# A change to a kernel

A Trainium2 kernel in raw Bass. Each change is traced through the code before it is run; then its result is given, and at the end why.

## The inputs

From the reference program:

~~~python
kernel_name = 'mk_flamingo_gated_d2_seqx_r8_8bfa4c'
~~~

The reference program's inputs, by name, type and shape:

~~~text
x: float32 [4, 256, 256]
ctx_512: float32 [4, 256, 64]
g_xattn: float32 [2]
g_ffn: float32 [2]
L0_xattn_W_k: float32 [64, 64]
L0_xattn_b_k: float32 [64]
L0_xattn_ln_gamma: float32 [256]
L0_xattn_ln_beta: float32 [256]
L0_ffn_gate_w: float32 [1024, 256]
L0_ffn_gate_b: float32 [1024]
L0_ffn_val_w: float32 [1024, 256]
L0_ffn_val_b: float32 [1024]
L0_ffn_out_w: float32 [256, 1024]
L0_ffn_out_b: float32 [256]
L1_xattn_Wq: float32 [2048, 256]
L1_xattn_w_kc_q: float32 [16, 128, 192]
L1_xattn_w_kc_kv: float32 [16, 128, 64]
L1_xattn_W_qr: float32 [16, 192, 64]
L1_xattn_W_kr: float32 [16, 64, 64]
L1_xattn_Wo: float32 [256, 2048]
L1_ffn_gating_w: float32 [256, 8]
L1_ffn_w1: float32 [8, 256, 1024]
L1_ffn_b1: float32 [8, 1024]
L1_ffn_w2: float32 [8, 1024, 256]
L1_ffn_b2: float32 [8, 256]
~~~

## The kernel

This version passes the check below. Parts that the changes do not touch are left out, as marked.

~~~python
from contextlib import ExitStack
import numpy as np
import concourse.bass as bass
from concourse import mybir
ALU = mybir.AluOpType
ACT = mybir.ActivationFunctionType
AX = mybir.AxisListType
F32 = mybir.dt.float32
F16 = mybir.dt.float16
BF16 = mybir.dt.bfloat16
U32 = mybir.dt.uint32
P = 128
B, S, D = 4, 256, 256
T = B * S
NT = T // P
TPB = S // P
KC = D // P
DC = 64
FH = 4 * D
NH, HK, DCQ = 16, 128, 192
HALF = DCQ // 2
G = 4
NG = NH // G
QT = G * HALF // P
NGB = B * NG
NHB = B * NH
NE, TOPK, EH = 8, 2, 1024
MH = EH // P
CAP = -(-T * TOPK * 5 // (NE * 4))
SLOTS = NE * CAP
RW = 2 * D + 2 * (1 + NE)
WS = 64.0
MAGIC = 12582912.0
PASSES = ((0, 0), (0, 1), (1, 0))
TURN = (0, 2, 1, 3)
def program(nc, A, out):
    ctx = ExitStack()
    with ctx:
        def sb(name, shape, dt=F32):
            return ctx.enter_context(nc.sbuf_tensor(name, shape, dt))
        def sem(name):
            return ctx.enter_context(nc.semaphore(name))
        def carve(arena, kb):
            at = [0]
            def take(shape, dt=F32):
                n = int(np.prod(shape)) * (4 if dt in (F32, U32) else 2) // 4
                a = arena[:, at[0]:at[0] + n]
                at[0] += n
                assert at[0] <= kb * 256, (at[0], kb)
                if dt != F32:
                    a = a.bitcast(dt)
                if len(shape) == 2:
                    a = a.rearrange("p (a b) -> p a b", a=shape[0])
                if len(shape) == 3:
                    a = a.rearrange("p (a b c) -> p a b c", a=shape[0], b=shape[1])
                return a
            return take
        psum = ctx.enter_context(nc.psum_tensor("psum", [P, 8 * 512], F32))
        bank = [psum[:, 512 * i:512 * i + 512] for i in range(8)]
# ... lines 60 to 62 left out
        identf = sb("identf", [P, P])
        ident16 = sb("ident16", [P, P], F16)
# ... lines 65 to 75 left out
        mhalf = sb("mhalf", [P, NT])
        magic = sb("magic", [P, 1])
        rstd = sb("rstd", [P, NT])
        lp = carve(sb("lp", [P, 74 * 256]), 74)
        yt_f = lp([KC, T])
        yth = yt_f[:, 0, :].bitcast(F16).rearrange("p (a b) -> p a b", a=KC)
        ytl = yt_f[:, 1, :].bitcast(F16).rearrange("p (a b) -> p a b", a=KC)
# ... lines 83 to 86 left out
        tabs = lp([2 * QT * 2 * S])
        cosq, sinq = [tabs[:, i * 2 * QT * S:(i + 1) * 2 * QT * S].rearrange("p (a b) -> p a b", a=QT) for i in range(2)]
        kvt = [lp([T], F16) for _ in range(2)]
        kvr = [lp([NT, DC], F16) for _ in range(2)]
        lw = sb("lw", [P, 34 * 256])
        se = sb("se", [P, 69 * 256])
        w0 = carve(lw, 34)
# ... lines 94 to 118 left out
        qT = w1([2, D], BF16)
        fo = w1([D])
        w2 = carve(lw, 34)
        raw = w2([2, 512])
        t1 = w2([2, 512])
        t2 = w2([2, 512])
        rope = w2([QT, 512])
        qz = [w2([2, 512], F16) for _ in range(2)]
        e_sb = w2([2, 512])
        at = [w2([2, 512], F16) for _ in range(2)]
        cxn = w2([512])
        ct = [w2([512], F16) for _ in range(2)]
        kvdup = raw.rearrange("p a b -> p (a b)").rearrange("p (t j d) -> p t j d", t=NT, j=2)
        nmax = sb("nmax", [P, 2, TPB])
        esum = sb("esum", [P, 2, TPB, G])
        rsum = sb("rsum", [P, 2, TPB, G])
        kcos = sb("kcos", [P, TPB, DC])
        ksin = sb("ksin", [P, TPB, DC])
        s1 = carve(se, 69)
# ... lines 138 to 168 left out
        rows = rows_w.bitcast(F16).rearrange("p (t c) -> p t c", t=NT)
# ... lines 170 to 172 left out
        yt4 = s3([KC, S])
# ... lines 174 to 185 left out
        gwt = sb("gwt", [P, KC, NE])
        trib = sb("trib", [P, P], BF16)
        onesb = sb("onesb", [P, P], BF16)
# ... lines 189 to 212 left out
        buf_d = nc.dram_tensor("dispatch", (SLOTS + P, RW // 2), U32).ap()
# ... lines 214 to 233 left out
        v_kr, p_kr, a_kr, v_krl = sem("v_kr"), sem("p_kr"), sem("a_kr"), sem("v_krl")
        p_qb, v_t1, v_t2, g_rope = sem("p_qb"), sem("v_t1"), sem("v_t2"), sem("g_rope")
        p_qz, a_qz, v_qz = sem("p_qz"), sem("a_qz"), sem("v_qz")
        p_sc, v_max, a_exp, p_at, a_at, v_at, p_cx = (sem("p_sc"), sem("v_max"), sem("a_exp"), sem("p_at"),
                                                     sem("a_at"), sem("v_at"), sem("p_cx"))
        v_norm, p_ct, a_ct, v_ct, p_out = sem("v_norm"), sem("p_ct"), sem("a_ct"), sem("v_ct"), sem("p_out")
        v_y3, g_row, p_yT3, a_yT3, p_lg = sem("v_y3"), sem("g_row"), sem("p_yT3"), sem("a_yT3"), sem("p_lg")
        v_el, a_el, v_oh, p_pos, v_idx, v_meta = sem("v_el"), sem("a_el"), sem("v_oh"), sem("p_pos"), sem("v_idx"), sem("v_meta")
# ... lines 242 to 244 left out
        UD = 5 * FH // 8
        NCONST = 16 * 14
        KB = 3 * NG + NH // 2
        NSET = KB + 8
# ... lines 249 to 257 left out
            return bk, st, [m[:, :, :, g * G * HALF + 2 * P:(g + 1) * G * HALF] for m in m1]
        def tiles_at(n):
            g, h = n // G, n % G
            return [c for c in {2: [QT * (g + 2)], 3: [QT * (g + 2) + 1, QT * (g + 2) + 2]}.get(h, []) if c < QT * NGB]
        def routed(n, at):
            return [n // NH - 1] if n >= NH and n % NH == at else []
        def tile_bank(c):
            return bank[(0, 1, 0)[c % QT]]
        def pair_of(b):
            return slice(TPB * b, TPB * b + TPB)
        block = ctx.enter_context(nc.Block())
# ... lines 269 to 330 left out
        def _(pool):
            chain = [0]
            def link(ins):
                chain[0] += 1
                ins.then_inc(c_pool, 1)
                pool.wait_ge(c_pool, chain[0])
# ... lines 337 to 341 left out
            def inv_std(a, b, stat, src, ve, dst, eps):
                link(nc.gpsimd.tensor_scalar(ve[:, a:b], src[:, a:b, 1], eps, None, ALU.add))
                nc.gpsimd.tensor_tensor(dst[:, a:b], ve[:, a:b], mhalf[:, a:b], ALU.pow).then_inc(stat, 1)
# ... lines 345 to 359 left out
            def set_low(u):
                pool.wait_ge(a_set, u + 1)
                _, src, dst = unit(u)
                nc.gpsimd.tensor_tensor(dst[1], src, dst[0], ALU.subtract).then_inc(g_set, 1)
# ... lines 364 to 369 left out
            def rows_std(b):
                pool.wait_ge(s_stat, 3 + b)
                inv_std(TPB * b, TPB * b + TPB, s_rstd, mv, vareps, rstd, 1e-5)
# ... lines 373 to 381 left out
            def rotate(c):
                pool.wait_ge(v_t2, 2 * c + 2)
                pool.wait_ge(v_t1, c + 1)
                if c >= QT:
                    pool.wait_ge(p_qz, c // QT)
                nc.gpsimd.tensor_tensor(rope[:, c % QT, :], t1[:, c % 2, :], t2[:, c % 2, :], ALU.add)\
                    .then_inc(g_rope, 1)
            def route_std(b):
                pool.wait_ge(s_stat, 3 + B + b)
                inv_std(TPB * b, TPB * b + TPB, s_rstd, mv, vareps, rstd, 1e-5)
            def route_rows(b):
                for t in (TPB * b, TPB * b + 1):
                    pool.wait_ge(v_y3, t + 1)
                    link(nc.gpsimd.tensor_copy(rows[:, t, 0:D], y_sb[:, t, :]))
                    nc.gpsimd.tensor_tensor(rows[:, t, D:2 * D], y_sb[:, t, :], rows[:, t, 0:D], ALU.subtract)\
                        .then_inc(g_row, 1)
            def route_out(b):
                pool.wait_ge(v_idx, b + 1)
                pool.wait_ge(g_row, TPB * (b + 1))
                if b == 0:
                    pool.wait_ge(d_zero, 16 * (SLOTS // (2 * CAP)))
                for i in range(TPB * TOPK * b, TPB * TOPK * (b + 1)):
                    nc.gpsimd.indirect_dma_start(
                        out=buf_d[:, :], out_offset=bass.IndirectOffsetOnAxis(ap=scat[:, i:i + 1], axis=0),
                        in_=rows_u[:, i // TOPK, :], in_offset=None).then_inc(d_scat, 16)
            for c in range(2 * QT):
                rotate(c)
            for n in range(NHB):
                for c in tiles_at(n):
                    rotate(c)
                for b in routed(n, 3):
                    route_std(b)
                for b in routed(n, 4):
                    route_rows(b)
                for b in routed(n, 13):
                    route_out(b)
            route_std(B - 1)
            route_rows(B - 1)
            route_out(B - 1)
            def add_rows(e, i):
                k = 3 * e + i
                w = min(P, CAP - P * i)
                pool.wait_ge(v_oe, k + 1)
                if k == 0:
                    pool.wait_ge(d_out, 16 * B)
# ... lines 427 to 444 left out
        def _(act):
            A_ = nc.scalar.activation
# ... lines 447 to 527 left out
                A_(yth[:, :, b * S:(b + 1) * S], bank[b % 2][:, :].rearrange("p (a b) -> p a b", a=KC), ACT.Copy)\
                    .then_inc(a_yT2, 1)
            act.wait_ge(v_kr, 2)
            A_(kvr[0], kvdup[:, :, 0, :], ACT.Copy).then_inc(a_kr, 1)
            for i in range(2):
                act.wait_ge(p_kr, i + 1)
                A_(kvt[0][:, 512 * i:512 * i + 512], bank[2 + i][:, :], ACT.Copy).then_inc(a_kr, 1)
            def qz_high(g):
                act.wait_ge(p_qz, g + 1)
                if g >= 2:
                    act.wait_ge(p_sc, G * (g - 1))
                A_(qz[0][:, g % 2, :].rearrange("p (a b) -> p a b", a=2), qz_ps, ACT.Copy).then_inc(a_qz, 1)
            def exps(n):
                g, h = n // G, n % G
                act.wait_ge(v_max, n + 1)
                if n >= 2:
                    act.wait_ge(p_at, n - 1)
                if h == 0 and g >= 2:
                    act.wait_ge(v_norm, g - 1)
                for st in range(TPB):
                    A_(e_sb[:, n % 2, st * S:(st + 1) * S], bank[3 + n % 2][:, st * S:(st + 1) * S], ACT.Exp,
                       bias=nmax[:, n % 2, st:st + 1], accum_out=esum[:, g % 2, st, TURN[h]:TURN[h] + 1]).then_inc(a_exp, 1)
            def at_high(n):
                act.wait_ge(p_at, n + 1)
                if n >= 2:
                    act.wait_ge(p_cx, n - 1)
                A_(at[0][:, n % 2, :], bank[5][:, :], ACT.Copy).then_inc(a_at, 1)
            def ct_high(g):
                act.wait_ge(p_ct, g + 1)
                if g >= 1:
                    act.wait_ge(p_out, g)
                A_(ct[0], bank[2][:, :], ACT.Copy).then_inc(a_ct, 1)
            def split_high(k):
                e, q = k // 4, k % 4
                act.wait_ge(d_e, 32 * (e + 1))
                if e >= 2:
                    act.wait_ge(p_oe, 3 * (e - 1))
                A_(we[q // 2][0][:, e % 2, (q % 2) * EH:(q % 2 + 1) * EH],
                   eraw[:, q // 2, (q % 2) * EH:(q % 2 + 1) * EH], ACT.Copy, scale=WS).then_inc(a_we, 1)
            def route_turned(b):
                act.wait_ge(p_yT3, b + 1)
                if b >= 1:
                    act.wait_ge(p_lg, b)
                A_(yt4, bank[0][:, :].rearrange("p (a b) -> p a b", a=KC), ACT.Copy).then_inc(a_yT3, 1)
            def route_exp(b):
                act.wait_ge(v_el, b + 1)
                A_(el[:, pair_of(b), :], el[:, pair_of(b), :], ACT.Exp).then_inc(a_el, 1)
            qz_high(0)
            exps(0)
            for n in range(NHB):
                g, h = n // G, n % G
                at_high(n)
                if n + 1 < NHB:
                    exps(n + 1)
                if h == 1 and g + 1 < NGB:
                    qz_high(g + 1)
                if h == 2 and g >= 1:
                    ct_high(g - 1)
                if n in (24, 28, 32, 36):
                    split_high((n - 24) // 4)
                for b in routed(n, 5):
                    route_turned(b)
                for b in routed(n, 10):
                    route_exp(b)
# ... lines 592 to 612 left out
        def _(dve):
            V = nc.vector
            chain = [0]
            def link(ins):
                chain[0] += 1
                ins.then_inc(c_dve, 1)
                dve.wait_ge(c_dve, chain[0])
            def normed(t, sig):
                V.tensor_scalar(y_sb[:, t, :], x_sb[:, t, :], mv[:, t, 0:1], rstd[:, t:t + 1],
                                ALU.subtract, ALU.mult).then_inc(sig, 1)
# ... lines 623 to 772 left out
            for j in range(2):
                V.tensor_copy(kt[:, :, j, :], ctx_n[:, :, :]).then_inc(v_kr, 1)
            norm_rows(B - 1)
            for b in range(B):
                dve.wait_ge(a_yT2, b + 1)
                V.tensor_tensor(ytl[:, :, b * S:(b + 1) * S], bank[b % 2][:, :].rearrange("p (a b) -> p a b", a=KC),
                                yth[:, :, b * S:(b + 1) * S], ALU.subtract).then_inc(v_yT2, 1)
            dve.wait_ge(a_kr, 1)
            V.tensor_tensor(kvr[1], kt[:, :, 0, :], kvr[0], ALU.subtract).then_inc(v_krl, 1)
            for i in range(2):
                dve.wait_ge(a_kr, i + 2)
                V.tensor_tensor(kvt[1][:, 512 * i:512 * i + 512], bank[2 + i][:, :],
                                kvt[0][:, 512 * i:512 * i + 512], ALU.subtract).then_inc(v_krl, 1)
            V.tensor_scalar(tgx1[:, :], tgx[:, 1:2], 1.0 / WS, None, ALU.mult)
            dve.wait_ge(d_t, 32)
            dve.wait_ge(v_krl, 3)
            def turn(c):
                dve.wait_ge(p_qb, c + 1)
                if c >= 2:
                    dve.wait_ge(g_rope, c - 1)
                r = tile_bank(c).rearrange("p (h s) -> p h s", h=2)
                sn = sinq[:, c % QT, :].rearrange("p (h s) -> p h s", h=2)
                o = t2[:, c % 2, :].rearrange("p (h s) -> p h s", h=2)
                V.tensor_tensor(o[:, 0, :], r[:, 1, :], sn[:, 0, :], ALU.mult).then_inc(v_t2, 1)
                V.tensor_tensor(o[:, 1, :], r[:, 0, :], sn[:, 1, :], ALU.mult).then_inc(v_t2, 1)
                V.tensor_tensor(t1[:, c % 2, :], tile_bank(c)[:, :], cosq[:, c % QT, :], ALU.mult).then_inc(v_t1, 1)
            def qz_low(g):
                dve.wait_ge(a_qz, g + 1)
                hi, lo = [q[:, g % 2, :].rearrange("p (a b) -> p a b", a=2) for q in qz]
                V.tensor_tensor(lo, qz_ps, hi, ALU.subtract).then_inc(v_qz, 1)
            def maxima(n):
                dve.wait_ge(p_sc, n + 1)
                if n >= 2:
                    dve.wait_ge(a_exp, TPB * (n - 1))
                V.tensor_reduce(nmax[:, n % 2, :], bank[3 + n % 2][:, :].rearrange("p (a b) -> p a b", a=TPB),
                                AX.X, ALU.max, negate=True).then_inc(v_max, 1)
            def at_low(n):
                dve.wait_ge(a_at, n + 1)
                V.tensor_tensor(at[1][:, n % 2, :], bank[5][:, :], at[0][:, n % 2, :], ALU.subtract).then_inc(v_at, 1)
            def norm(g):
                dve.wait_ge(a_exp, TPB * G * (g + 1))
                rs = rsum[:, g % 2].rearrange("p a b -> p (a b)")
                link(V.reciprocal(rs, esum[:, g % 2].rearrange("p a b -> p (a b)")))
                dve.wait_ge(p_cx, G * (g + 1))
                if g >= 1:
                    dve.wait_ge(p_ct, g)
                V.tensor_tensor(cxn.rearrange("p (a b) -> p a b", b=DC),
                                bank[6][:, :].rearrange("p (a b) -> p a b", b=DC),
                                rs.unsqueeze(2).broadcast_to([P, TPB * G, DC]), ALU.mult).then_inc(v_norm, 1)
            def ct_low(g):
                dve.wait_ge(a_ct, g + 1)
                V.tensor_tensor(ct[1], bank[2][:, :], ct[0], ALU.subtract).then_inc(v_ct, 1)
            def update(b):
                dve.wait_ge(p_out, NG * (b + 1))
                ts = slice(TPB * b, TPB * b + TPB)
                V.scalar_tensor_tensor(x_sb[:, ts, :], bank[7][:, :].rearrange("p (a b) -> p a b", a=TPB), tgx1[:, 0:1],
# ... lines 829 to 835 left out
            def route_stats(b):
                dve.wait_ge(s_upd, 2 * NT + b + 1)
                stats_of(b)
# ... lines 839 to 842 left out
            def route_logits(b):
                ts = pair_of(b)
                dve.wait_ge(p_lg, b + 1)
                lg = bank[0][:, 0:TPB * NE].rearrange("p (a b) -> p a b", a=TPB)
                link(V.tensor_reduce(mx[:, ts], lg, AX.X, ALU.max))
                V.tensor_tensor(el[:, ts, :], lg, mx[:, ts].unsqueeze(2).broadcast_to([P, TPB, NE]), ALU.subtract)\
                    .then_inc(v_el, 1)
# ... lines 850 to 880 left out
            def route_place(b):
                ts = pair_of(b)
                js = slice(TPB * TOPK * b, TPB * TOPK * (b + 1))
                dve.wait_ge(p_pos, b + 1)
                cnt = bank[0][:, 0:TPB * NE].rearrange("p (a b) -> p a b", a=TPB)
                for k in range(TOPK):
                    ins = V.tensor_tensor(pr[:, ts, k, :], cnt, oh[:, ts, k, :], ALU.mult)
                link(ins)
# ... lines 889 to 893 left out
                                            ALU.subtract, ALU.mult))
                V.tensor_scalar(scat[:, js], sl2[:, ts, :].rearrange("p a b -> p (a b)"), spare[:, 0:1], None, ALU.add)\
                    .then_inc(v_idx, 1)
            for g in range(2):
                for c in range(QT * g, QT * g + QT):
                    turn(c)
                if g == 0:
                    qz_low(0)
            maxima(0)
            maxima(1)
            for n in range(NHB):
                g, h = n // G, n % G
                if n % 2 == 1 and n + 1 < NHB:
                    maxima(n + 1)
                at_low(n)
                if h == 0 and g >= 1:
                    norm(g - 1)
                if n % 2 == 1 and n + 2 < NHB:
                    maxima(n + 2)
                for c in tiles_at(n):
                    turn(c)
                if h == 1 and g + 1 < NGB:
                    qz_low(g + 1)
                if h == 2 and g >= 1:
                    ct_low(g - 1)
                if h == 3 and g >= 1 and g % NG == 0:
# ... lines 920 to 980 left out
        def _(pe):
            M = nc.tensor.matmul
            TR = nc.tensor.transpose
# ... lines 984 to 1129 left out
            def queries(c):
                g, t = c // QT, c % QT
                b, col = g // NG, (g % NG) * G * HALF + t * P
                if c == 0:
                    pe.wait_ge(v_yT2, B)
                    pe.wait_ge(g_set, KB)
                if t == 1 and g >= 1:
                    pe.wait_ge(v_qz, g)
                if t == 0 and c >= 1:
                    pe.wait_ge(v_t1, c)
                if t == 2:
                    pe.wait_ge(v_t1, c - 1)
                for half in range(2):
                    n = 0
                    for a, w in PASSES:
                        for kc in range(KC):
                            ins = M(tile_bank(c)[:, half * S:(half + 1) * S], m1[w][:, kc, half, col:col + P],
                                    (yth, ytl)[a][:, kc, b * S:(b + 1) * S], start=(n == 0), stop=(n == 5))
                            n += 1
                ins.then_inc(p_qb, 1)
            def latent(g):
                pe.wait_ge(g_rope, QT * (g + 1))
                if g == 0:
                    pe.wait_ge(a_set, NSET)
                    pe.wait_ge(v_krl, 3)
                if g >= 1:
                    pe.wait_ge(v_qz, g)
                if g >= 3:
                    pe.wait_ge(v_ct, g - 2)
                x, y = bank[1], bank[2]
                for half in range(2):
                    z = zp[:, (g % NG) * 2 + half, :]
                    cols = slice(half * S, (half + 1) * S)
                    for t, po in ((0, 0), (1, DC)):
                        M(x[po:po + DC, 0:S], z[0:DC, t * DC:(t + 1) * DC], rope[0:DC, t, cols],
                          start=(half == 0), stop=False, skip_group_check=True)
                        M(y[po:po + DC, 0:S], z[DC:P, t * DC:(t + 1) * DC], rope[DC:P, t, cols],
                          start=(half == 0), stop=False, skip_group_check=True)
                for half in range(2):
                    z = zp[:, (g % NG) * 2 + half, :]
                    cols = slice(half * S, (half + 1) * S)
                    M(x[:, 0:S], z[0:DC, P:2 * P], rope[0:DC, 2, cols], start=False, stop=(half == 1),
                      skip_group_check=True)
                    ins = M(y[:, 0:S], z[DC:P, P:2 * P], rope[DC:P, 2, cols], start=False, stop=(half == 1),
                            skip_group_check=True)
                ins.then_inc(p_qz, 1)
            def scores(p):
                g, pair = p // 2, p % 2
                b = g // NG
                if pair == 0:
                    pe.wait_ge(v_qz, g + 1)
                if p >= 1:
                    pe.wait_ge(a_exp, TPB * 2 * p)
                for st in range(TPB):
                    col = pair * S + st * P
                    for i, (a, w) in enumerate(PASSES):
                        done = st == TPB - 1 and i == 2
                        top = M(bank[3][:, st * S:(st + 1) * S], qz[a][0:DC, g % 2, col:col + P],
                                kvt[w][0:DC, b * S:(b + 1) * S], start=(i == 0), stop=(i == 2))
                        if done:
                            top.then_inc(p_sc, 1)
                        low = M(bank[4][:, st * S:(st + 1) * S], qz[a][DC:P, g % 2, col:col + P],
                                kvt[w][DC:P, b * S:(b + 1) * S], start=(i == 0), stop=(i == 2))
                        if done:
                            low.then_inc(p_sc, 1)
            def turn_scores(n):
                pe.wait_ge(a_exp, TPB * (n + 1))
                if n >= 1:
                    pe.wait_ge(v_at, n)
                for st in range(TPB):
                    for lt in range(TPB):
                        ins = TR(bank[5][:, lt * S + st * P:lt * S + (st + 1) * P],
                                 e_sb[:, n % 2, st * S + lt * P:st * S + (lt + 1) * P], identf[:, :])
                ins.then_inc(p_at, 1)
            def context(n):
                g, h, b = n // G, n % G, n // NH
                at64 = TURN[h] * DC
                pe.wait_ge(v_at, n + 1)
                if h == 0 and g >= 1:
                    pe.wait_ge(v_norm, g)
                for st in range(TPB):
                    k = 0
                    for lt in range(TPB):
                        for a, w in PASSES:
                            ins = M(bank[6][:, st * S + at64:st * S + at64 + DC],
                                    at[a][:, n % 2, lt * S + st * P:lt * S + (st + 1) * P],
                                    kvr[w][:, TPB * b + lt, :], start=(k == 0), stop=(k == 5))
                            k += 1
                ins.then_inc(p_cx, 1)
            def turn_context(g):
                pe.wait_ge(v_norm, g + 1)
                pe.wait_ge(v_qz, min(g + 3, NGB))
                for st in range(TPB):
                    for pair in range(2):
                        ins = TR(bank[2][:, pair * S + st * P:pair * S + (st + 1) * P],
                                 cxn[:, st * S + pair * P:st * S + (pair + 1) * P], identf[:, :])
                ins.then_inc(p_ct, 1)
            def project(g):
                b = g // NG
                pe.wait_ge(v_ct, g + 1)
                if g % NG == 0 and b >= 1:
                    pe.wait_ge(s_upd, 2 * NT + b)
                for pair in range(2):
                    for a, w in PASSES:
                        for st in range(TPB):
                            first = g % NG == 0 and pair == 0 and (a, w) == (0, 0)
                            last = g % NG == NG - 1 and pair == 1 and (a, w) == PASSES[-1]
                            ins = M(bank[7][:, st * S:(st + 1) * S], ct[a][:, pair * S + st * P:pair * S + (st + 1) * P],
                                    nn[w][:, 2 * (g % NG) + pair, :], start=(first and st == 0), stop=last,
                                    skip_group_check=True)
                ins.then_inc(p_out, 1)
            def route_turn(b):
                pe.wait_ge(v_y3, TPB * (b + 1))
                pe.wait_ge(v_t1, min(QT * (NG * (b + 1) + 3), QT * NGB))
                for it in range(TPB):
                    for kc in range(KC):
                        ins = TR(bank[0][:, kc * S + it * P:kc * S + (it + 1) * P],
                                 y_sb[:, TPB * b + it, kc * P:(kc + 1) * P], identf[:, :])
                ins.then_inc(p_yT3, 1)
            def route_logits(b):
                pe.wait_ge(a_yT3, b + 1)
                pe.wait_ge(v_t1, min(QT * (NG * (b + 1) + 4), QT * NGB))
                for t in range(TPB):
                    for kc in range(KC):
                        ins = M(bank[0][:, t * NE:(t + 1) * NE], yt4[:, kc, t * P:(t + 1) * P], gwt[:, kc, :],
                                start=(kc == 0), stop=(kc == KC - 1))
                ins.then_inc(p_lg, 1)
            def route_count(b):
                pe.wait_ge(v_oh, b + 1)
                pe.wait_ge(v_t1, min(QT * (NG * (b + 1) + 5), QT * NGB))
                oh2 = ohs[:, :, :].rearrange("p a b -> p (a b)")
                t0 = TPB * b
                M(bank[0][:, 0:TPB * NE], trib[:, :], oh2[:, t0 * NE:(t0 + TPB) * NE], start=True, stop=False,
                  skip_group_check=True)
                for j in range(t0):
                    M(bank[0][:, 0:TPB * NE], onesb[:, :], oh2[:, j * NE:(j + TPB) * NE], start=False, stop=False,
                      skip_group_check=True)
                M(bank[0][:, NE:2 * NE], onesb[:, :], oh2[:, 0:NE], start=False, stop=True,
                  skip_group_check=True).then_inc(p_pos, 1)
            for g in range(2):
                for c in range(QT * g, QT * g + QT):
                    queries(c)
                if g == 0:
                    latent(0)
            scores(0)
            for n in range(NHB):
                g, h = n // G, n % G
                if n % 2 == 1 and n + 1 < NHB:
                    scores((n + 1) // 2)
                turn_scores(n)
                if n >= 1:
                    context(n - 1)
                for b in routed(n, 6):
                    pe.wait_ge(a_yT3, b + 1)
                for b in routed(n, 10):
                    pe.wait_ge(v_el, b + 1)
                for b in routed(n, 14):
                    pe.wait_ge(v_idx, b + 1)
                for c in tiles_at(n):
                    queries(c)
                if h == 1 and g + 1 < NGB:
                    latent(g + 1)
                if h == 2 and g >= 1:
                    turn_context(g - 1)
                if h == 3 and g >= 1:
                    project(g - 1)
                for b in routed(n, 5):
                    route_turn(b)
                for b in routed(n, 8):
                    route_logits(b)
                for b in routed(n, 12):
                    route_count(b)
            context(NHB - 1)
            turn_context(NGB - 1)
# ... lines 1304 to 1353 left out
def tables():
# ... lines 1355 to 1361 left out
    at = np.concatenate([np.arange(2 * P) % DC, DC + np.arange(P) % (HALF - DC)])
    both = [np.stack([t[:, at].T, t[:, at + HALF].T], axis=1) for t in (cos, sin)]
    cosq, sinq = [(b.reshape(QT, P, 2 * S).transpose(1, 0, 2) / np.float32(WS)).astype(np.float32) for b in both]
    ks, kc = rot(S, DC)
# ... lines 1366 to 1370 left out
    return {
# ... lines 1372 to 1374 left out
        "iota8": np.tile(np.arange(NE, dtype=np.float32), (P, 1)),
    }
def kernel(**inputs):
# ... lines 1378 to 1383 left out
        for hh in range(G):
# ... lines 1385 to 1407 left out
    for name, v in arrays.items():
        v = np.ascontiguousarray(v)
        feeds[f"in_{name}"] = v
        aps[name] = nc.dram_tensor(f"in_{name}", v.shape, mybir.dt.from_np(v.dtype), kind="ExternalInput").ap()
    out = nc.dram_tensor("out_x", (T + CAP, D), F32, kind="ExternalOutput").ap()
# ... lines 1413 to 1416 left out
~~~

## The check

Each version is built for the chip and then run in the instruction-level simulator with its race detector on. The run must end, and the outputs must be finite and agree with the reference within bounds. A version can fail by a data race, a semaphore race, a deadlock, NaN or inf, wrong values, a read of memory that it has not written, or a refusal by the build. The simulator fills memory that was never written with NaN and refuses most reads of bytes that still belong to an earlier tile.

## Change 1, to the kernel above

~~~diff
--- before.py
+++ after.py
@@ -33,6 +33,7 @@
 MAGIC = 12582912.0
 PASSES = ((0, 0), (0, 1), (1, 0))
 TURN = (0, 2, 1, 3)
+DA = DC + 1
 def program(nc, A, out):
     ctx = ExitStack()
     with ctx:
@@ -76,7 +77,7 @@
         mhalf = sb("mhalf", [P, NT])
         magic = sb("magic", [P, 1])
         rstd = sb("rstd", [P, NT])
-        lp = carve(sb("lp", [P, 74 * 256]), 74)
+        lp = carve(sb("lp", [P, 75 * 256]), 75)
         yt_f = lp([KC, T])
         yth = yt_f[:, 0, :].bitcast(F16).rearrange("p (a b) -> p a b", a=KC)
         ytl = yt_f[:, 1, :].bitcast(F16).rearrange("p (a b) -> p a b", a=KC)
@@ -87,7 +88,7 @@
         tabs = lp([2 * QT * 2 * S])
         cosq, sinq = [tabs[:, i * 2 * QT * S:(i + 1) * 2 * QT * S].rearrange("p (a b) -> p a b", a=QT) for i in range(2)]
         kvt = [lp([T], F16) for _ in range(2)]
-        kvr = [lp([NT, DC], F16) for _ in range(2)]
+        kvr = [lp([NT, DC + 2], F16) for _ in range(2)]
         lw = sb("lw", [P, 34 * 256])
         se = sb("se", [P, 69 * 256])
         w0 = carve(lw, 34)
@@ -119,19 +120,19 @@
         qT = w1([2, D], BF16)
         fo = w1([D])
         w2 = carve(lw, 34)
-        raw = w2([2, 512])
+        raw = w2([1024])
         t1 = w2([2, 512])
         t2 = w2([2, 512])
         rope = w2([QT, 512])
         qz = [w2([2, 512], F16) for _ in range(2)]
         e_sb = w2([2, 512])
-        at = [w2([2, 512], F16) for _ in range(2)]
+        at_lo = w2([4, 512], F16)
+        at = [raw.bitcast(F16).rearrange("p (a b) -> p a b", a=4), at_lo]
         cxn = w2([512])
         ct = [w2([512], F16) for _ in range(2)]
-        kvdup = raw.rearrange("p a b -> p (a b)").rearrange("p (t j d) -> p t j d", t=NT, j=2)
-        nmax = sb("nmax", [P, 2, TPB])
-        esum = sb("esum", [P, 2, TPB, G])
-        rsum = sb("rsum", [P, 2, TPB, G])
+        kvdup = raw.rearrange("p (t j d) -> p t j d", t=NT, j=2)
+        nmax = sb("nmax", [P, 2, 2, TPB], F16)
+        rsum = sb("rsum", [P, 2, TPB * G])
         kcos = sb("kcos", [P, TPB, DC])
         ksin = sb("ksin", [P, TPB, DC])
         s1 = carve(se, 69)
@@ -234,8 +235,8 @@
         v_kr, p_kr, a_kr, v_krl = sem("v_kr"), sem("p_kr"), sem("a_kr"), sem("v_krl")
         p_qb, v_t1, v_t2, g_rope = sem("p_qb"), sem("v_t1"), sem("v_t2"), sem("g_rope")
         p_qz, a_qz, v_qz = sem("p_qz"), sem("a_qz"), sem("v_qz")
-        p_sc, v_max, a_exp, p_at, a_at, v_at, p_cx = (sem("p_sc"), sem("v_max"), sem("a_exp"), sem("p_at"),
-                                                     sem("a_at"), sem("v_at"), sem("p_cx"))
+        p_sc, v_max, p_st, a_exp, a_at, g_at, p_cx = (sem("p_sc"), sem("v_max"), sem("p_st"), sem("a_exp"),
+                                                     sem("a_at"), sem("g_at"), sem("p_cx"))
         v_norm, p_ct, a_ct, v_ct, p_out = sem("v_norm"), sem("p_ct"), sem("a_ct"), sem("v_ct"), sem("p_out")
         v_y3, g_row, p_yT3, a_yT3, p_lg = sem("v_y3"), sem("g_row"), sem("p_yT3"), sem("a_yT3"), sem("p_lg")
         v_el, a_el, v_oh, p_pos, v_idx, v_meta = sem("v_el"), sem("a_el"), sem("v_oh"), sem("p_pos"), sem("v_idx"), sem("v_meta")
@@ -258,11 +259,13 @@
             return bk, st, [m[:, :, :, g * G * HALF + 2 * P:(g + 1) * G * HALF] for m in m1]
         def tiles_at(n):
             g, h = n // G, n % G
-            return [c for c in {2: [QT * (g + 2)], 3: [QT * (g + 2) + 1, QT * (g + 2) + 2]}.get(h, []) if c < QT * NGB]
+            return [c for c in ([QT * (g + 2) + h] if h < QT else []) if c < QT * NGB]
         def routed(n, at):
             return [n // NH - 1] if n >= NH and n % NH == at else []
         def tile_bank(c):
-            return bank[(0, 1, 0)[c % QT]]
+            return bank[7] if c < 2 * QT and c % 2 == 1 else bank[0]
+        def score_bank(k):
+            return bank[3 + k % 3]
         def pair_of(b):
             return slice(TPB * b, TPB * b + TPB)
         block = ctx.enter_context(nc.Block())
@@ -404,16 +407,26 @@
                     nc.gpsimd.indirect_dma_start(
                         out=buf_d[:, :], out_offset=bass.IndirectOffsetOnAxis(ap=scat[:, i:i + 1], axis=0),
                         in_=rows_u[:, i // TOPK, :], in_offset=None).then_inc(d_scat, 16)
+            def at_low(n):
+                pool.wait_ge(a_at, n + 1)
+                if n >= 4:
+                    pool.wait_ge(p_cx, n - 3)
+                nc.gpsimd.tensor_tensor(at[1][:, n % 4, :], e_sb[:, n % 2, :], at[0][:, n % 4, :], ALU.subtract)\
+                    .then_inc(g_at, 1)
             for c in range(2 * QT):
                 rotate(c)
+            at_low(0)
+            at_low(1)
             for n in range(NHB):
+                if n + 2 < NHB:
+                    at_low(n + 2)
                 for c in tiles_at(n):
                     rotate(c)
                 for b in routed(n, 3):
                     route_std(b)
                 for b in routed(n, 4):
                     route_rows(b)
-                for b in routed(n, 13):
+                for b in routed(n, 14):
                     route_out(b)
             route_std(B - 1)
             route_rows(B - 1)
@@ -528,30 +541,27 @@
                 A_(yth[:, :, b * S:(b + 1) * S], bank[b % 2][:, :].rearrange("p (a b) -> p a b", a=KC), ACT.Copy)\
                     .then_inc(a_yT2, 1)
             act.wait_ge(v_kr, 2)
-            A_(kvr[0], kvdup[:, :, 0, :], ACT.Copy).then_inc(a_kr, 1)
+            A_(kvr[0][:, :, 0:DC], kvdup[:, :, 0, :], ACT.Copy).then_inc(a_kr, 1)
             for i in range(2):
                 act.wait_ge(p_kr, i + 1)
                 A_(kvt[0][:, 512 * i:512 * i + 512], bank[2 + i][:, :], ACT.Copy).then_inc(a_kr, 1)
             def qz_high(g):
                 act.wait_ge(p_qz, g + 1)
                 if g >= 2:
-                    act.wait_ge(p_sc, G * (g - 1))
+                    act.wait_ge(p_st, G * (g - 1))
                 A_(qz[0][:, g % 2, :].rearrange("p (a b) -> p a b", a=2), qz_ps, ACT.Copy).then_inc(a_qz, 1)
             def exps(n):
-                g, h = n // G, n % G
-                act.wait_ge(v_max, n + 1)
+                act.wait_ge(p_st, n + 1)
+                if n == 0:
+                    act.wait_ge(v_krl, 3)
                 if n >= 2:
-                    act.wait_ge(p_at, n - 1)
-                if h == 0 and g >= 2:
-                    act.wait_ge(v_norm, g - 1)
-                for st in range(TPB):
-                    A_(e_sb[:, n % 2, st * S:(st + 1) * S], bank[3 + n % 2][:, st * S:(st + 1) * S], ACT.Exp,
-                       bias=nmax[:, n % 2, st:st + 1], accum_out=esum[:, g % 2, st, TURN[h]:TURN[h] + 1]).then_inc(a_exp, 1)
+                    act.wait_ge(g_at, n - 1)
+                A_(e_sb[:, n % 2, :], score_bank(4 * (n // 2) + 2 + n % 2)[:, :], ACT.Exp).then_inc(a_exp, 1)
             def at_high(n):
-                act.wait_ge(p_at, n + 1)
-                if n >= 2:
-                    act.wait_ge(p_cx, n - 1)
-                A_(at[0][:, n % 2, :], bank[5][:, :], ACT.Copy).then_inc(a_at, 1)
+                act.wait_ge(a_exp, n + 1)
+                if n >= 4:
+                    act.wait_ge(p_cx, n - 3)
+                A_(at[0][:, n % 4, :], e_sb[:, n % 2, :], ACT.Copy).then_inc(a_at, 1)
             def ct_high(g):
                 act.wait_ge(p_ct, g + 1)
                 if g >= 1:
@@ -573,19 +583,25 @@
                 act.wait_ge(v_el, b + 1)
                 A_(el[:, pair_of(b), :], el[:, pair_of(b), :], ACT.Exp).then_inc(a_el, 1)
             qz_high(0)
+            qz_high(1)
             exps(0)
+            exps(1)
+            at_high(0)
+            at_high(1)
             for n in range(NHB):
                 g, h = n // G, n % G
-                at_high(n)
-                if n + 1 < NHB:
-                    exps(n + 1)
-                if h == 1 and g + 1 < NGB:
-                    qz_high(g + 1)
+                if n % 2 == 0 and n + 2 < NHB:
+                    exps(n + 2)
+                    exps(n + 3)
+                    at_high(n + 2)
+                    at_high(n + 3)
+                if h == 3 and g + 2 < NGB:
+                    qz_high(g + 2)
                 if h == 2 and g >= 1:
                     ct_high(g - 1)
                 if n in (24, 28, 32, 36):
                     split_high((n - 24) // 4)
-                for b in routed(n, 5):
+                for b in routed(n, 7):
                     route_turned(b)
                 for b in routed(n, 10):
                     route_exp(b)
@@ -778,7 +794,8 @@
                 V.tensor_tensor(ytl[:, :, b * S:(b + 1) * S], bank[b % 2][:, :].rearrange("p (a b) -> p a b", a=KC),
                                 yth[:, :, b * S:(b + 1) * S], ALU.subtract).then_inc(v_yT2, 1)
             dve.wait_ge(a_kr, 1)
-            V.tensor_tensor(kvr[1], kt[:, :, 0, :], kvr[0], ALU.subtract).then_inc(v_krl, 1)
+            V.memset(kvr[0][:, :, DC:DA], 1.0)
+            V.tensor_tensor(kvr[1][:, :, 0:DC], kt[:, :, 0, :], kvr[0][:, :, 0:DC], ALU.subtract).then_inc(v_krl, 1)
             for i in range(2):
                 dve.wait_ge(a_kr, i + 2)
                 V.tensor_tensor(kvt[1][:, 512 * i:512 * i + 512], bank[2 + i][:, :],
@@ -800,25 +817,28 @@
                 dve.wait_ge(a_qz, g + 1)
                 hi, lo = [q[:, g % 2, :].rearrange("p (a b) -> p a b", a=2) for q in qz]
                 V.tensor_tensor(lo, qz_ps, hi, ALU.subtract).then_inc(v_qz, 1)
-            def maxima(n):
-                dve.wait_ge(p_sc, n + 1)
-                if n >= 2:
-                    dve.wait_ge(a_exp, TPB * (n - 1))
-                V.tensor_reduce(nmax[:, n % 2, :], bank[3 + n % 2][:, :].rearrange("p (a b) -> p a b", a=TPB),
-                                AX.X, ALU.max, negate=True).then_inc(v_max, 1)
-            def at_low(n):
-                dve.wait_ge(a_at, n + 1)
-                V.tensor_tensor(at[1][:, n % 2, :], bank[5][:, :], at[0][:, n % 2, :], ALU.subtract).then_inc(v_at, 1)
+            def maxima(p):
+                for k in range(2):
+                    dve.wait_ge(p_sc, 2 * p + k + 1)
+                    if p >= 2:
+                        dve.wait_ge(p_st, 2 * (p - 1))
+                    V.tensor_reduce(nmax[:, p % 2, k, :], score_bank(4 * p + k).rearrange("p (a b) -> p a b", a=TPB),
+                                    AX.X, ALU.max, negate=True).then_inc(v_max, 1)
             def norm(g):
-                dve.wait_ge(a_exp, TPB * G * (g + 1))
-                rs = rsum[:, g % 2].rearrange("p a b -> p (a b)")
-                link(V.reciprocal(rs, esum[:, g % 2].rearrange("p a b -> p (a b)")))
                 dve.wait_ge(p_cx, G * (g + 1))
+                rs = rsum[:, g % 2, :]
+                six = bank[6][:, 0:6 * DA].rearrange("p (a h d) -> p a h d", a=TPB, h=3)
+                two = bank[1][:, S:S + 2 * DA].rearrange("p (a d) -> p a d", a=TPB)
+                rs6 = rs[:, 0:6].rearrange("p (a h) -> p a h", a=TPB)
+                V.reciprocal(rs6, six[:, :, :, DC])
+                link(V.reciprocal(rs[:, 6:8], two[:, :, DC]))
                 if g >= 1:
                     dve.wait_ge(p_ct, g)
-                V.tensor_tensor(cxn.rearrange("p (a b) -> p a b", b=DC),
-                                bank[6][:, :].rearrange("p (a b) -> p a b", b=DC),
-                                rs.unsqueeze(2).broadcast_to([P, TPB * G, DC]), ALU.mult).then_inc(v_norm, 1)
+                o = cxn.rearrange("p (a h d) -> p a h d", a=TPB, h=G)
+                V.tensor_tensor(o[:, :, 0:3, :], six[:, :, :, 0:DC], rs6.unsqueeze(3).broadcast_to([P, TPB, 3, DC]),
+                                ALU.mult)
+                V.tensor_tensor(o[:, :, 3, :], two[:, :, 0:DC], rs[:, 6:8].unsqueeze(2).broadcast_to([P, TPB, DC]),
+                                ALU.mult).then_inc(v_norm, 1)
             def ct_low(g):
                 dve.wait_ge(a_ct, g + 1)
                 V.tensor_tensor(ct[1], bank[2][:, :], ct[0], ALU.subtract).then_inc(v_ct, 1)
@@ -843,7 +863,7 @@
             def route_logits(b):
                 ts = pair_of(b)
                 dve.wait_ge(p_lg, b + 1)
-                lg = bank[0][:, 0:TPB * NE].rearrange("p (a b) -> p a b", a=TPB)
+                lg = bank[2][:, 0:TPB * NE].rearrange("p (a b) -> p a b", a=TPB)
                 link(V.tensor_reduce(mx[:, ts], lg, AX.X, ALU.max))
                 V.tensor_tensor(el[:, ts, :], lg, mx[:, ts].unsqueeze(2).broadcast_to([P, TPB, NE]), ALU.subtract)\
                     .then_inc(v_el, 1)
@@ -882,7 +902,7 @@
                 ts = pair_of(b)
                 js = slice(TPB * TOPK * b, TPB * TOPK * (b + 1))
                 dve.wait_ge(p_pos, b + 1)
-                cnt = bank[0][:, 0:TPB * NE].rearrange("p (a b) -> p a b", a=TPB)
+                cnt = bank[2][:, 0:TPB * NE].rearrange("p (a b) -> p a b", a=TPB)
                 for k in range(TOPK):
                     ins = V.tensor_tensor(pr[:, ts, k, :], cnt, oh[:, ts, k, :], ALU.mult)
                 link(ins)
@@ -894,26 +914,24 @@
                                             ALU.subtract, ALU.mult))
                 V.tensor_scalar(scat[:, js], sl2[:, ts, :].rearrange("p a b -> p (a b)"), spare[:, 0:1], None, ALU.add)\
                     .then_inc(v_idx, 1)
-            for g in range(2):
-                for c in range(QT * g, QT * g + QT):
-                    turn(c)
-                if g == 0:
-                    qz_low(0)
+            for c in range(QT):
+                turn(c)
+            qz_low(0)
+            for c in range(QT, 2 * QT):
+                turn(c)
             maxima(0)
+            qz_low(1)
             maxima(1)
             for n in range(NHB):
                 g, h = n // G, n % G
-                if n % 2 == 1 and n + 1 < NHB:
-                    maxima(n + 1)
-                at_low(n)
+                if n % 2 == 1 and n + 3 < NHB:
+                    maxima(n // 2 + 2)
                 if h == 0 and g >= 1:
                     norm(g - 1)
-                if n % 2 == 1 and n + 2 < NHB:
-                    maxima(n + 2)
                 for c in tiles_at(n):
                     turn(c)
-                if h == 1 and g + 1 < NGB:
-                    qz_low(g + 1)
+                if h == 3 and g + 2 < NGB:
+                    qz_low(g + 2)
                 if h == 2 and g >= 1:
                     ct_low(g - 1)
                 if h == 3 and g >= 1 and g % NG == 0:
@@ -1133,11 +1151,9 @@
                 if c == 0:
                     pe.wait_ge(v_yT2, B)
                     pe.wait_ge(g_set, KB)
-                if t == 1 and g >= 1:
-                    pe.wait_ge(v_qz, g)
-                if t == 0 and c >= 1:
+                if c >= 2 * QT:
                     pe.wait_ge(v_t1, c)
-                if t == 2:
+                elif c >= 2:
                     pe.wait_ge(v_t1, c - 1)
                 for half in range(2):
                     n = 0
@@ -1156,6 +1172,7 @@
                     pe.wait_ge(v_qz, g)
                 if g >= 3:
                     pe.wait_ge(v_ct, g - 2)
+                    pe.wait_ge(v_norm, g - 2)
                 x, y = bank[1], bank[2]
                 for half in range(2):
                     z = zp[:, (g % NG) * 2 + half, :]
@@ -1173,47 +1190,65 @@
                     ins = M(y[:, 0:S], z[DC:P, P:2 * P], rope[DC:P, 2, cols], start=False, stop=(half == 1),
                             skip_group_check=True)
                 ins.then_inc(p_qz, 1)
-            def scores(p):
+            def max_scores(p):
                 g, pair = p // 2, p % 2
                 b = g // NG
                 if pair == 0:
                     pe.wait_ge(v_qz, g + 1)
                 if p >= 1:
-                    pe.wait_ge(a_exp, TPB * 2 * p)
+                    pe.wait_ge(v_max, 2 * p)
+                    pe.wait_ge(a_exp, 2 * p - 1)
                 for st in range(TPB):
                     col = pair * S + st * P
                     for i, (a, w) in enumerate(PASSES):
                         done = st == TPB - 1 and i == 2
-                        top = M(bank[3][:, st * S:(st + 1) * S], qz[a][0:DC, g % 2, col:col + P],
+                        top = M(score_bank(4 * p)[:, st * S:(st + 1) * S], qz[a][0:DC, g % 2, col:col + P],
                                 kvt[w][0:DC, b * S:(b + 1) * S], start=(i == 0), stop=(i == 2))
                         if done:
                             top.then_inc(p_sc, 1)
-                        low = M(bank[4][:, st * S:(st + 1) * S], qz[a][DC:P, g % 2, col:col + P],
+                        low = M(score_bank(4 * p + 1)[:, st * S:(st + 1) * S], qz[a][DC:P, g % 2, col:col + P],
                                 kvt[w][DC:P, b * S:(b + 1) * S], start=(i == 0), stop=(i == 2))
                         if done:
                             low.then_inc(p_sc, 1)
-            def turn_scores(n):
-                pe.wait_ge(a_exp, TPB * (n + 1))
-                if n >= 1:
-                    pe.wait_ge(v_at, n)
-                for st in range(TPB):
+            def turned_scores(p):
+                g, pair = p // 2, p % 2
+                b = g // NG
+                pe.wait_ge(v_max, 2 * p + 2)
+                if p >= 1:
+                    pe.wait_ge(a_exp, 2 * p)
+                sides = (score_bank(4 * p + 2), score_bank(4 * p + 3))
+                cols = slice(pair * S, (pair + 1) * S)
+                for lt in range(TPB):
+                    keys = slice(b * S + lt * P, b * S + (lt + 1) * P)
+                    for i, (a, w) in enumerate(PASSES):
+                        for k in range(2):
+                            rows = slice(k * DC, (k + 1) * DC)
+                            M(sides[k][:, lt * S:(lt + 1) * S], kvt[w][rows, keys], qz[a][rows, g % 2, cols],
+                              start=(lt == 0 and i == 0), stop=False, skip_group_check=True)
+                for k in range(2):
                     for lt in range(TPB):
-                        ins = TR(bank[5][:, lt * S + st * P:lt * S + (st + 1) * P],
-                                 e_sb[:, n % 2, st * S + lt * P:st * S + (lt + 1) * P], identf[:, :])
-                ins.then_inc(p_at, 1)
+                        for st in range(TPB):
+                            ins = M(sides[k][:, lt * S + st * P:lt * S + (st + 1) * P],
+                                    nmax[:, p % 2, k, st:st + 1].broadcast_to([P, P]), ident16[:, :],
+                                    start=False, stop=True, skip_group_check=True)
+                    ins.then_inc(p_st, 1)
             def context(n):
                 g, h, b = n // G, n % G, n // NH
-                at64 = TURN[h] * DC
-                pe.wait_ge(v_at, n + 1)
+                hh = TURN[h]
+                pe.wait_ge(g_at, n + 1)
                 if h == 0 and g >= 1:
                     pe.wait_ge(v_norm, g)
+                if h == 3:
+                    pe.wait_ge(v_qz, min(g + 3, NGB))
                 for st in range(TPB):
+                    at65 = (st * 3 + hh) * DA if hh < 3 else S + st * DA
                     k = 0
                     for lt in range(TPB):
                         for a, w in PASSES:
-                            ins = M(bank[6][:, st * S + at64:st * S + at64 + DC],
-                                    at[a][:, n % 2, lt * S + st * P:lt * S + (st + 1) * P],
-                                    kvr[w][:, TPB * b + lt, :], start=(k == 0), stop=(k == 5))
+                            d = DC if w else DA
+                            ins = M(bank[6 if hh < 3 else 1][:, at65:at65 + d],
+                                    at[a][:, n % 4, lt * S + st * P:lt * S + (st + 1) * P],
+                                    kvr[w][:, TPB * b + lt, 0:d], start=(k == 0), stop=(k == 5), skip_group_check=True)
                             k += 1
                 ins.then_inc(p_cx, 1)
             def turn_context(g):
@@ -1240,7 +1275,7 @@
                 ins.then_inc(p_out, 1)
             def route_turn(b):
                 pe.wait_ge(v_y3, TPB * (b + 1))
-                pe.wait_ge(v_t1, min(QT * (NG * (b + 1) + 3), QT * NGB))
+                pe.wait_ge(v_t1, min(QT * (NG * (b + 1) + 4), QT * NGB))
                 for it in range(TPB):
                     for kc in range(KC):
                         ins = TR(bank[0][:, kc * S + it * P:kc * S + (it + 1) * P],
@@ -1248,56 +1283,60 @@
                 ins.then_inc(p_yT3, 1)
             def route_logits(b):
                 pe.wait_ge(a_yT3, b + 1)
-                pe.wait_ge(v_t1, min(QT * (NG * (b + 1) + 4), QT * NGB))
+                pe.wait_ge(v_qz, min(NG * (b + 1) + 4, NGB))
                 for t in range(TPB):
                     for kc in range(KC):
-                        ins = M(bank[0][:, t * NE:(t + 1) * NE], yt4[:, kc, t * P:(t + 1) * P], gwt[:, kc, :],
+                        ins = M(bank[2][:, t * NE:(t + 1) * NE], yt4[:, kc, t * P:(t + 1) * P], gwt[:, kc, :],
                                 start=(kc == 0), stop=(kc == KC - 1))
                 ins.then_inc(p_lg, 1)
             def route_count(b):
                 pe.wait_ge(v_oh, b + 1)
-                pe.wait_ge(v_t1, min(QT * (NG * (b + 1) + 5), QT * NGB))
+                pe.wait_ge(v_qz, min(NG * (b + 1) + 5, NGB))
                 oh2 = ohs[:, :, :].rearrange("p a b -> p (a b)")
                 t0 = TPB * b
-                M(bank[0][:, 0:TPB * NE], trib[:, :], oh2[:, t0 * NE:(t0 + TPB) * NE], start=True, stop=False,
+                M(bank[2][:, 0:TPB * NE], trib[:, :], oh2[:, t0 * NE:(t0 + TPB) * NE], start=True, stop=False,
                   skip_group_check=True)
                 for j in range(t0):
-                    M(bank[0][:, 0:TPB * NE], onesb[:, :], oh2[:, j * NE:(j + TPB) * NE], start=False, stop=False,
+                    M(bank[2][:, 0:TPB * NE], onesb[:, :], oh2[:, j * NE:(j + TPB) * NE], start=False, stop=False,
                       skip_group_check=True)
-                M(bank[0][:, NE:2 * NE], onesb[:, :], oh2[:, 0:NE], start=False, stop=True,
+                M(bank[2][:, NE:2 * NE], onesb[:, :], oh2[:, 0:NE], start=False, stop=True,
                   skip_group_check=True).then_inc(p_pos, 1)
-            for g in range(2):
-                for c in range(QT * g, QT * g + QT):
-                    queries(c)
-                if g == 0:
-                    latent(0)
-            scores(0)
+            for c in range(QT):
+                queries(c)
+            latent(0)
+            for c in range(QT, 2 * QT):
+                queries(c)
+            max_scores(0)
+            latent(1)
+            turned_scores(0)
+            max_scores(1)
             for n in range(NHB):
                 g, h = n // G, n % G
-                if n % 2 == 1 and n + 1 < NHB:
-                    scores((n + 1) // 2)
-                turn_scores(n)
+                if n % 2 == 0 and n + 2 < NHB:
+                    turned_scores(n // 2 + 1)
+                if n % 2 == 1 and n + 3 < NHB:
+                    max_scores(n // 2 + 2)
                 if n >= 1:
                     context(n - 1)
-                for b in routed(n, 6):
+                for b in routed(n, 8):
                     pe.wait_ge(a_yT3, b + 1)
+                for c in tiles_at(n):
+                    queries(c)
+                if h == 3 and g + 2 < NGB:
+                    latent(g + 2)
                 for b in routed(n, 10):
                     pe.wait_ge(v_el, b + 1)
                 for b in routed(n, 14):
                     pe.wait_ge(v_idx, b + 1)
-                for c in tiles_at(n):
-                    queries(c)
-                if h == 1 and g + 1 < NGB:
-                    latent(g + 1)
                 if h == 2 and g >= 1:
                     turn_context(g - 1)
                 if h == 3 and g >= 1:
                     project(g - 1)
-                for b in routed(n, 5):
+                for b in routed(n, 7):
                     route_turn(b)
-                for b in routed(n, 8):
+                for b in routed(n, 9):
                     route_logits(b)
-                for b in routed(n, 12):
+                for b in routed(n, 13):
                     route_count(b)
             context(NHB - 1)
             turn_context(NGB - 1)
~~~

### Trace

1. Hunks in order.
 - `DA = 65`; `lp` grows 74 to 75 KiB; `kvr` rows grow to 66 fp16.
 - The `w2` arena: `raw` becomes flat, `at[0]` is laid over `raw`, and `at_lo` is new, with four slots each. `nmax` becomes fp16 `[2,2,TPB]`, `esum` goes, `rsum` is reshaped.
 - Semaphores `p_at`, `v_at` are replaced by `p_st`, `g_at`.
 - `tiles_at` gives one tile at h = 0, 1, 2; `tile_bank` is bank 7 for c = 1, 3, 5, else bank 0; `score_bank(k)` is bank 3 + k%3.
 - Pool gains `at_low`, and `route_out` moves to 14.
 - ACT: `exps` covers a whole bank with no bias; `at_high` reads `e_sb`; `qz_high` runs two groups ahead.
 - DVE: a ones memset, `maxima(p)`, a new `norm`, routing reads in bank 2.
 - PE: `queries` waits, `latent` gains a `v_norm` wait, `max_scores`, `turned_scores`, `context` over banks 6 and 1, routing in bank 2 at 7/9/13.

2. Space. QT = 3. `w2` in KiB: 4 + 4 + 4 + 6 + 4 + 4 + 4 + 2 + 2 = 34, so the assert of 34 holds exactly. Each `kvr` is 8·66·2 = 1056 bytes against 1024, 64 more in all; 75 KiB covers that. The whole SBUF total cannot be formed.

3. Is `raw` free when `at[0]` lands there? `kvdup` is read by the ACT copy into `kvr[0]`, by the key turns (`p_kr`) and, as `kt`, by DVE (its definition is left out). `exps(0)` adds `act.wait_ge(v_krl, 3)`; that count includes the DVE subtract and both `kvt` lows, which follow `a_kr` and therefore `p_kr`. `at_high(0)` follows on ACT. Free.

4. Ones column. `V.memset(kvr[0][:, :, DC:DA], 1.0)` carries no increment, but the next three DVE instructions raise `v_krl`, and DVE is a strict FIFO engine; PE waits `v_krl` 3 in `latent(0)`. `context` uses `d = DC if w else DA`, so column 64 of `kvr[1]`, never written, is never read. Passes (0,0) and (1,0) give the sum of hi and lo. The first, k = 0, has width 65, so all 65 columns start cleanly.

5. Score banks. PE order is max 0, turned 0, max 1, turned 1 (n=0), max 2 (n=1), turned 2: k runs consecutively and bank k replaces k-3.
 - Max p: 4p replaces the second max of p-1 (`v_max` 2p); 4p+1 replaces turned head 2p-2 (`a_exp` 2p-1). Both are waited for.
 - Turned p: 4p+2 replaces head 2p-1 (`a_exp` 2p); 4p+3 replaces the first max of p (`v_max` 2p+2). Both are waited for.
 - Head n sits in `score_bank(4*(n//2)+2+n%2)`, matching `sides`.

6. `turned_scores` arithmetic. The output has keys on partitions and queries on columns. `start` only at lt=0, i=0 clears the bank's bits, and the lt=1 columns then overwrite first, as the Trainium skill describes for groups sharing a bank. The two row halves go to different banks. The broadcast `nmax` stationary times `ident16` adds nmax[q] to every key row. The fp16 rounding of the maximum is the same in numerator and in the ones-column sum, so it cancels. `nmax[p%2]` is rewritten after `p_st` 2(p-1), which is turned(p-2) complete. The reduce writes fp16, but its operation is max, not a sum; whether the builder objects is not shown.

7. `e_sb` and `at`. `exps(n)` waits `g_at` n-1: Pool finished head n-2, which itself waited for that head's `a_at`. `at_high(n)` and `at_low(n)` wait `p_cx` n-3 for four slots, so context(n-4) is complete. `context` waits `g_at` n+1, which implies `a_at`. Pool operands are all SBUF.

8. Prelude. PE: queries 0..2, `latent(0)`, queries 3..5, max 0, `latent(1)`, turned 0, max 1. c=2 waits `v_t1` 1 (bank 0 freed by turn 0), c=3 waits 2 (bank 7), c=6 waits 6. DVE: turns 0..2, `qz_low(0)`, turns 3..5, `maxima(0)`, `qz_low(1)`, `maxima(1)`. `latent(1)` needs `g_rope` 6 and `v_qz` 1. max 1 needs `a_exp` 1, from exps(0) after `p_st` 1. No cycle.

9. Was bank 7 possibly still being read by set-up when c=1 writes it? `unit`'s banks are left out. `queries(0)` waits `v_yT2` 4, hence all `a_yT2`; the printed ACT code after that loop holds no set-up copies, so ACT's earlier work precedes it. Later, `project(0)` waits `v_ct` 1, after turn 5 on DVE.

10. Bank 1 shared by latent (columns 0:256) and head 3 (256:386). Context (g,3) is issued at (g+1,0), after latent(g+2) at (g,3), and waits `v_qz` g+3, so ACT and DVE have left the bank. latent(g) waits `v_norm` g-2, so norm(g-3) has read it. Bank 6 ends at 390 columns, and head 0 waits `v_norm` g. `TURN[3]` = 3, so the `hh < 3` test and the `h == 3` wait agree.

11. `norm`. Shapes: `rs6` [P,2,3] against `six[..., DC]`; the products have three free dimensions, 2×3×64. `link` on the second reciprocal orders both before use. `cxn` keeps its [st][head][64] order, guarded by `p_ct` g.

12. Steady state, g=4, n=16..19. ACT at n=16 runs exps 18, 19: needs `p_st` 20, turned(9), issued by PE at n=16, which needs `a_exp` 18 from ACT n=14. `at_high(19)` needs `p_cx` 16: context(15) at PE n=16. At n=19 latent(6) needs `g_rope` 21 (Pool n=18, whose at_low(20) needs ACT n=18) and `v_ct` 4 (DVE n=18). `qz_high(6)` waits `p_st` 20, and group 4's readers of that slot are done. All are available earlier.

13. Routing in bank 2. Logits at offset 9: latents up to 4(b+1)+3 are consumed at `v_qz` 4(b+1)+4, exactly the wait; earlier `v_ct` was waited by that latent. `turn_context` at 10 comes after the `v_el` wait. Count at 13 waits `v_qz` 4(b+1)+5, and `v_idx` is waited before `turn_context` at 14. `route_turn` at 7 waits `v_t1` 3(4(b+1)+4), all tiles through offset 6, and queries at 8 wait `a_yT3`.
 The DVE places of these calls are left out. With logits at DVE 8, PE reaches the end of n=9 needing only `v_max` 12 (DVE n=7) and the turn of n=8. With placing at 12, PE n=13 needs `v_max` 16 (DVE n=11). The `v_el` and `v_idx` waits now follow `queries`, so later DVE places also work.

14. Tail. `context(63)`, `turn_context(15)` wait `v_qz` 16. Lines after that are left out; whether an unseen line names a removed semaphore cannot be read.

15. Weighing. No printed line yields a fault. The riskiest new access is head 3's context in bank 1 beside the latent output; `pe.wait_ge(v_qz, min(g + 3, NGB))` and `pe.wait_ge(v_norm, g - 2)` close it. Residual risk lies in the fp16 max output and unseen tail lines. The forecast is a pass.

Verdict before the run: it passes the check (chance of passing: 79 in 100).

### Result

The version passed the check. It also gave the right result on a Trainium2 chip.

## Why change 1 passed

A near version deadlocked:

~~~text
DeadlockException: Deadlock detected!
simulate(): machine quiescent with 43 timeline(s) still parked — deadlock:
  core 0 I-1252: parked on SemWait { wait: SyncWait { sync_type: semaphore, id: 178, ant_name: Some("p_qz"), wait_mode: sem_ge_imm, wait_value: Some(2), wait_reg: None }, receive_overhead_ns: 8 }
  core 0 I-2464: parked on SemWait { wait: SyncWait { sync_type: semaphore, id: 181, ant_name: Some("p_sc"), wait_mode: sem_ge_imm, wait_value: Some(1), wait_reg: None }, receive_overhead_ns: 7 }
  core 0 I-289: parked on SemWait { wait: SyncWait { sync_type: semaphore, id: 176, ant_name: Some("v_t2"), wait_mode: sem_ge_imm, wait_value: Some(8), wait_reg: None }, receive_overhead_ns: 8 }
[cut]
~~~

From that version to this one:

~~~diff
--- before.py
+++ after.py
@@ -918,7 +918,7 @@
                 turn(c)
             qz_low(0)
-            maxima(0)
             for c in range(QT, 2 * QT):
                 turn(c)
+            maxima(0)
             qz_low(1)
             maxima(1)
@@ -1173,4 +1173,5 @@
                 if g >= 3:
                     pe.wait_ge(v_ct, g - 2)
+                    pe.wait_ge(v_norm, g - 2)
                 x, y = bank[1], bank[2]
                 for half in range(2):
@@ -1224,5 +1225,5 @@
                             rows = slice(k * DC, (k + 1) * DC)
                             M(sides[k][:, lt * S:(lt + 1) * S], kvt[w][rows, keys], qz[a][rows, g % 2, cols],
-                              start=(i == 0), stop=False, skip_group_check=True)
+                              start=(lt == 0 and i == 0), stop=False, skip_group_check=True)
                 for k in range(2):
                     for lt in range(TPB):
@@ -1238,4 +1239,6 @@
                 if h == 0 and g >= 1:
                     pe.wait_ge(v_norm, g)
+                if h == 3:
+                    pe.wait_ge(v_qz, min(g + 3, NGB))
                 for st in range(TPB):
                     at65 = (st * 3 + hh) * DA if hh < 3 else S + st * DA
~~~

The place most easily broken is the new prelude order over tile banks 0 and 7. `queries(5)` reuses bank 7 and waits `v_t1` 4 through `elif c >= 2: pe.wait_ge(v_t1, c - 1)`. Only `turn(3)` on DVE gives that fourth count. PE issues `queries(3)` to `queries(5)` before `max_scores(0)`, the first source of `p_sc`.

The passing version therefore runs turns 3 to 5 on DVE before `maxima(0)`. In the near version `maxima(0)` came first. DVE then waited for `p_sc` 1, while by the code PE stood at `queries(5)`, since turns 0 to 2 give only `v_t1` 3; that timeline is in the cut part. The three printed waits fit. I-2464 on `p_sc` 1 is `maxima(0)`. I-289 on `v_t2` 8 is `rotate(3)`, since 2·3+2 = 8. I-1252 on `p_qz` 2 is `qz_high(1)`, whose `latent(1)` comes after `max_scores(0)` on PE.

The deciding rule comes from the code, with the message agreeing: each engine takes its waits in program order, so a DVE wait may not precede the turn that PE needs before it can raise that semaphore.

The trace in hindsight. Step 8 decided it: it set the PE order beside the DVE order and found no cycle, though it left out the wait of c=5 on `v_t1` 4.

Step 1 is false in "routing in bank 2 at 7/9/13": `route_turn`, at 7, still writes bank 0; only the logits and the count moved to bank 2. Step 11 is too wide in "the products have three free dimensions": the second product has two, 2×64.

Step 9 is false in "holds no set-up copies": the `kvr[0]` and `kvt[0]` copies follow that loop, reading `kvdup` and banks 2 and 3; none reads bank 7.

Step 13 is false in "needing only `v_max` 12 (DVE n=7) and the turn of n=8": `context` of head 0, issued at offset 9, also waits `v_norm`, raised by `norm` at DVE offset 8. Its "later DVE places also work" is too wide: logits placed at DVE offset 10 after `ct_low` would deadlock, because PE waits `v_el` there before the `turn_context` that `ct_low` needs.

Steps 9, 13 and 14 touched left-out lines. The pass settles for the simulator the fp16 maximum's acceptance by the build and the unseen routing places.

To carry over. When a pipeline prelude is reordered across in-order engines, list each engine's waits in sequence and check that no wait stands ahead of the instruction that frees a bank for the very producer it waits on, here `maxima(0)` ahead of `turn(3)`.
